# Extra TensorE matmuls into the spare columns of the `pv` PSUM bank inside `times_v`

A Trainium2 kernel in raw Bass, reviewed for correctness before it was run.

## The reference

~~~python
import numpy as np
import jax
import jax.numpy as jnp
def _softmax(x, axis=-1):
    return jax.nn.softmax(x, axis=axis)
def _gelu(x):
    return jax.nn.gelu(x, approximate=True)
def _silu(x):
    return jax.nn.silu(x)
def _sigmoid(x):
    return jax.nn.sigmoid(x)
def _layernorm(x, axis=-1, eps=1e-05):
    m = jnp.mean(x, axis=axis, keepdims=True)
    v = jnp.var(x, axis=axis, keepdims=True)
    return (x - m) / jnp.sqrt(v + eps)
def _scatter_add(tgt, idx, src, axis=0):
    return tgt.at[idx].add(src)
def _segment_sum(src, seg, n):
    return jax.ops.segment_sum(src, seg, n)
kernel_name = 'mk_xattn_ffn_d1_seqx_r4_112bde'
def setup_inputs(seed: int=0):
    np.random.seed(seed)
    _w = jnp.asarray
    def _rec_inputs():
        import jax
        import jax.numpy as jnp
        _rk = jax.random.key(seed)
        x = -0.0005207 + 1.001 * jax.random.normal(jax.random.fold_in(_rk, 1), (32, 128, 256), jnp.float32)
        _lenS = 128 - jax.random.randint(jax.random.fold_in(_rk, 7), (32,), 0, max(1, 128 // 4) + 1, jnp.int32)
        _lenS2 = 128 - jax.random.randint(jax.random.fold_in(_rk, 8), (32,), 0, max(1, 128 // 4) + 1, jnp.int32)
        _ctx_1024P = jax.random.normal(jax.random.fold_in(_rk, 11), (32, 16, 256), jnp.float32)
        _ctx_1024c = jax.random.dirichlet(jax.random.fold_in(_rk, 511), 0.3 * jnp.ones((16,), jnp.float32), (32, 128))
        _ctx_1024t = jnp.einsum('bsk,bkd->bsd', _ctx_1024c, _ctx_1024P)
        _ctx_1024t = _ctx_1024t * jax.lax.rsqrt(jnp.mean(jnp.square(_ctx_1024t)) + 1e-12) * 0.953939
        ctx_1024 = -0.000514642 + 1.00011 * (_ctx_1024t + 0.3 * jax.random.normal(jax.random.fold_in(_rk, 611), (32, 128, 256), jnp.float32))
        return (x, ctx_1024)
    x, ctx_1024 = _rec_inputs()
    def _L0_xattn_setup():
        import jax, jax.numpy as jnp
        import numpy as np
        B, S, E, NH = (1, 512, 256, 8)
        DH = E // NH
        EPS = 1e-06
        LN_EPS = 1e-05
        key = jax.random.key(seed)
        ks = jax.random.split(key, 8)
        q = jax.random.normal(ks[0], (B, S, E), dtype=jnp.float32)
        k = jax.random.normal(ks[1], (B, S, E), dtype=jnp.float32)
        v = jax.random.normal(ks[2], (B, S, E), dtype=jnp.float32)
        scale = 1.0 / np.sqrt(3 * E)
        igate_w = jax.random.normal(ks[3], (NH, 3 * E), dtype=jnp.float32) * scale
        igate_b = jax.random.normal(ks[4], (NH,), dtype=jnp.float32) * 0.1
        fgate_w = jax.random.normal(ks[5], (NH, 3 * E), dtype=jnp.float32) * scale
        fgate_b = jnp.linspace(3.0, 6.0, NH, dtype=jnp.float32)
        out_w = 1.0 + 0.1 * jax.random.normal(ks[6], (E,), dtype=jnp.float32)
        return {'q': q, 'k': k, 'v': v, 'igate_w': igate_w, 'igate_b': igate_b, 'fgate_w': fgate_w, 'fgate_b': fgate_b, 'out_w': out_w}
    _L0_xattn_all = _L0_xattn_setup()
    _L0_xattn_in = {k: v for k, v in _L0_xattn_all.items() if k in ('igate_w', 'igate_b', 'fgate_w', 'fgate_b', 'out_w')}
    del _L0_xattn_all
    def _L0_ffn_setup():
        import jax, jax.numpy as jnp
        import numpy as np
        TOP_K = 2
        key = jax.random.key(seed)
        ks = jax.random.split(key, 6)
        B, S, D, F, E = (2, 512, 256, 1024, 8)
        sd = 1.0 / np.sqrt(D)
        sf = 1.0 / np.sqrt(F)
        return {'x': jax.random.normal(ks[0], (B, S, D), jnp.float32), 'gate_w': jax.random.normal(ks[1], (D, E), jnp.float32) * sd, 'w1': jax.random.normal(ks[2], (E, D, F), jnp.float32) * sd, 'b1': jax.random.normal(ks[3], (E, F), jnp.float32) * 0.01, 'w2': jax.random.normal(ks[4], (E, F, D), jnp.float32) * sf, 'b2': jax.random.normal(ks[5], (E, D), jnp.float32) * 0.01}
    _L0_ffn_all = _L0_ffn_setup()
    _L0_ffn_in = {k: v for k, v in _L0_ffn_all.items() if k in ('gate_w', 'w1', 'b1', 'w2', 'b2')}
    del _L0_ffn_all
    return {'x': x, 'ctx_1024': ctx_1024, 'L0_xattn_igate_w': _L0_xattn_in['igate_w'], 'L0_xattn_igate_b': _L0_xattn_in['igate_b'], 'L0_xattn_fgate_w': _L0_xattn_in['fgate_w'], 'L0_xattn_fgate_b': _L0_xattn_in['fgate_b'], 'L0_xattn_out_w': _L0_xattn_in['out_w'], 'L0_ffn_gate_w': _L0_ffn_in['gate_w'], 'L0_ffn_w1': _L0_ffn_in['w1'], 'L0_ffn_b1': _L0_ffn_in['b1'], 'L0_ffn_w2': _L0_ffn_in['w2'], 'L0_ffn_b2': _L0_ffn_in['b2']}
def reference(x, ctx_1024, L0_xattn_igate_w, L0_xattn_igate_b, L0_xattn_fgate_w, L0_xattn_fgate_b, L0_xattn_out_w, L0_ffn_gate_w, L0_ffn_w1, L0_ffn_b1, L0_ffn_w2, L0_ffn_b2):
    import jax
    import jax.numpy as jnp
    def _L0_xattn_ref(q, k, v, igate_w, igate_b, fgate_w, fgate_b, out_w):
        import jax, jax.numpy as jnp
        import numpy as np
        B, S, E, NH = (1, 512, 256, 8)
        DH = E // NH
        EPS = 1e-06
        LN_EPS = 1e-05
        Bq, Sq, Eq = q.shape
        nh = igate_b.shape[0]
        dh = Eq // nh
        gi = jnp.concatenate([q, k, v], axis=-1)
        ig = (gi @ igate_w.T + igate_b).transpose(0, 2, 1)
        fg = (gi @ fgate_w.T + fgate_b).transpose(0, 2, 1)
        qh = q.reshape(Bq, Sq, nh, dh).transpose(0, 2, 1, 3)
        kh = k.reshape(Bq, Sq, nh, dh).transpose(0, 2, 1, 3)
        vh = v.reshape(Bq, Sq, nh, dh).transpose(0, 2, 1, 3)
        log_f = jax.nn.log_sigmoid(fg)
        cs = jnp.cumsum(log_f, axis=-1)
        diff = cs[..., :, None] - cs[..., None, :]
        mask = jnp.tril(jnp.ones((Sq, Sq), dtype=bool))
        log_fg_mat = jnp.where(mask, diff, -jnp.inf)
        log_D = log_fg_mat + ig[..., None, :]
        max_log_D = jnp.max(log_D, axis=-1, keepdims=True)
        D = jnp.exp(log_D - max_log_D)
        qk = jnp.einsum('bhsd,bhtd->bhst', qh, kh) / jnp.sqrt(jnp.float32(dh))
        C = qk * D
        normalizer = jnp.maximum(jnp.abs(C.sum(-1, keepdims=True)), jnp.exp(-max_log_D))
        h = jnp.einsum('bhst,bhtd->bhsd', C / (normalizer + EPS), vh)
        mean = h.mean(-1, keepdims=True)
        var = ((h - mean) ** 2).mean(-1, keepdims=True)
        hn = (h - mean) / jnp.sqrt(var + LN_EPS)
        hn = hn * out_w.reshape(nh, dh)[None, :, None, :]
        return hn.transpose(0, 2, 1, 3).reshape(Bq, Sq, Eq)
    def _L0_ffn_ref(x, gate_w, w1, b1, w2, b2):
        import jax, jax.numpy as jnp
        import numpy as np
        TOP_K = 2
        B, S, D = x.shape
        T = B * S
        xf = x.reshape(T, D)
        gate_scores = jax.nn.softmax(xf @ gate_w, axis=-1)
        topk_scores, topk_idx = jax.lax.top_k(gate_scores, TOP_K)
        topk_scores = topk_scores / jnp.sum(topk_scores, axis=-1, keepdims=True)
        h = jax.nn.gelu(jnp.einsum('td,edf->etf', xf, w1) + b1[:, None, :], approximate=False)
        y = jnp.einsum('etf,efd->etd', h, w2) + b2[:, None, :]
        tok = jnp.arange(T)
        y_sel = y[topk_idx.T, tok[None, :]]
        out = jnp.einsum('kt,ktd->td', topk_scores.T, y_sel)
        return out.reshape(B, S, D)
    x = x + _L0_xattn_ref(_layernorm(x, axis=-1), ctx_1024, ctx_1024, L0_xattn_igate_w, L0_xattn_igate_b, L0_xattn_fgate_w, L0_xattn_fgate_b, L0_xattn_out_w)
    x = x + _L0_ffn_ref(_layernorm(x, axis=-1), L0_ffn_gate_w, L0_ffn_w1, L0_ffn_b1, L0_ffn_w2, L0_ffn_b2)
    return x
_drawn_inputs = setup_inputs
def setup_inputs(seed=0):
    import zlib
    import numpy as np
    out = dict(_drawn_inputs(seed))
    spreads = {}
    factors = {'L0_xattn_igate_b': 64.0, 'L0_ffn_b1': 8.0, 'L0_ffn_b2': 8.0}
    for name, (base, spread) in spreads.items():
        noise = np.random.default_rng([zlib.crc32(name.encode()), seed]).standard_normal(out[name].shape)
        drawn = base * np.exp(spread * noise) if base else spread * noise
        out[name] = jnp.asarray(drawn.astype(out[name].dtype))
    for name, factor in factors.items():
        out[name] = (out[name] * factor).astype(out[name].dtype)
    return out
~~~

## The kernel before

This version passed the check below.

Parts that the change does not touch are left out, as marked.

~~~python
from contextlib import ExitStack
import concourse.bass as bass
from concourse import mybir
ALU = mybir.AluOpType
ACT = mybir.ActivationFunctionType
AX = mybir.AxisListType.X
F32 = mybir.dt.float32
F16 = mybir.dt.float16
BF16 = mybir.dt.bfloat16
I32 = mybir.dt.int32
P = 128
R = 2 * P
EPS = 1e-6
LN_EPS = 1e-5
BIG = 1e30
W_SCALE = 64.0
class Chain:
    def __init__(self, sem, per_step):
        self.sem, self.per_step, self.base, self.n = sem, per_step, 0, 0
    def begin(self, step, n=0):
        self.base, self.n = step * self.per_step, n
    def inc(self, ins):
# ... lines 23 to 31 left out
def build(nc, x, ctx_in, igate_w, igate_b, fgate_w, fgate_b, out_w, gate_w, w1, b1, w2, b2, out):
    NB, S, D = x.shape
    NH = igate_b.shape[0]
    DH = D // NH
    HG = P // DH
    KC = D // P
    NE, _, F = w1.shape
    FC = F // P
    SB = 4
    NSTEP = NB // SB
    T = NB * S
    G = SB * NH
    QK_SCALE = float(DH) ** -0.5
    assert S == P and D == KC * P and NH == KC * HG and NSTEP % 2 == 0
    NT = (2 * T + NE * (R - 1)) // R
    NBIG = max((2 * T - k * (P + 1)) // R + k for k in range(NE + 1))
    NV = 2 * NE
    REGION = T + R
    PAD_ROW = NE * REGION
    TABLE = PAD_ROW + R
    ROW = D + P // 8
    F_TOK, F_REV, F_DIFF, F_SECOND = D, D + 1, D + 2, D + 3
    LOOP_TURNS = (NBIG - 3) // 4
    HALVES = ((0, 0), (0, 1), (1, 0))
    DVE_NEXT, DVE_GATES, DVE_HERE, DVE_LAST, ACT_NEXT, ACT_HERE, ACT_LAST = 11, 2, 11, 8, 1, 1, 1
    DVE_CHOOSE, DVE_RECORDS = 10, 12
    DVE_SPLIT = 3
# ... lines 59 to 62 left out
    table = nc.dram_tensor("expert_rows", (TABLE, ROW), F32, kind="Internal").ap()
    w1_dram = w1.rearrange("e (k p) f -> (e k) p f", p=P)
    w2_dram = w2.rearrange("e (h c p) d -> (e h) p c d", h=2, p=P)
    NPIECE = NE * 4
    PW = 1024
    assert NPIECE == NB and F == PW and FC * D == 2 * PW
    with ExitStack() as ctx:
        def sb(name, shape, dt=F32):
            return ctx.enter_context(nc.sbuf_tensor(name, shape, dt))
        def sem(name):
            return ctx.enter_context(nc.semaphore(name))
# ... lines 74 to 82 left out
        E = sb("decay_slots", [P, SB, NH, P])
# ... lines 84 to 90 left out
        low = sb("low", [3 * G, 1])
        ident_h = sb("ident_bf16", [P, P], BF16)
        minus_h = sb("minus_ident_f16", [P, P], F16)
        never = sb("minus_big_above", [P, P], BF16)
        pick = sb("pick_head", [3 * G, G], BF16)
        unpick = sb("minus_pick_head", [3 * G, G], BF16)
# ... lines 97 to 173 left out
        ps_s = ctx.enter_context(nc.psum_tensor("scores", [P, HG, 512], F32))
        ps_h = ctx.enter_context(nc.psum_tensor("pv", [P, 512], F32))
        ps_m = ctx.enter_context(nc.psum_tensor("gate_bank", [P, 512], F32))
        ps_x = ctx.enter_context(nc.psum_tensor("route_bank", [P, 512], F32))
        ps_t = ctx.enter_context(nc.psum_tensor("turn_bank", [P, 512], F32))
# ... lines 179 to 266 left out
        SCATTERED = SB * 16
# ... lines 268 to 275 left out
        with nc.Block() as block:
            @block.sync
            def _(sp):
# ... lines 279 to 335 left out
                def clear(row):
                    sp.dma_start(table[row, :].rearrange("(b p) w -> p b w", p=P),
                                 zeros.unsqueeze(1).broadcast_to([P, R // P, ROW])).then_inc(s_clear, 16)
                consts()
                run_steps(body, sp)
# ... lines 341 to 350 left out
            def _(pool):
                pool.memset(ident[:, :], 0.0).then_inc(s_c0, 1)
                pool.memset(tri[:, :], 1.0).then_inc(s_c0, 1)
                pool.memset(tri_s[:, :], 1.0).then_inc(s_c0, 1)
                for zero in (ident_h, minus_h, never, pick, unpick):
                    pool.memset(zero[:, :], 0.0).then_inc(s_c0, 1)
                pool.wait_ge(s_c0, 8)
# ... lines 358 to 364 left out
                pool.memset(low[:, :], -3e38).then_inc(s_cp, 1)
                pool.affine_select(out=never[:, :], in_=never[:, :], compare_op=ALU.is_ge, fill=-BIG,
                                   base=0, pattern=[[1, P]], channel_multiplier=-1).then_inc(s_cp, 1)
                for to, one in ((ident_h, 1.0), (minus_h, -1.0)):
                    pool.affine_select(out=to[:, :], in_=to[:, :], compare_op=ALU.not_equal, fill=one,
                                       base=0, pattern=[[-1, P]], channel_multiplier=1).then_inc(s_cp, 1)
# ... lines 371 to 411 left out
            def _(act):
# ... lines 413 to 488 left out
                def h_out(step, j):
                    g = number(step)
                    act.wait_ge(s_pv, g * SB + j + 1)
                    if j == 0 and some(step, 1):
                        act.wait_ge(s_x1, g)
                    h = ps_h[:, 0:NH * (DH + 1)].rearrange("p (h e) -> p h e", h=NH)
                    act.activation(Hs[:, j, :, :], h, ACT.Copy)
                    act.activation(work[:, j, :].rearrange("p (h e) -> p h e", h=NH), h[:, :, 0:DH],
                                   ACT.Square).then_inc(s_hev, 1)
                def h_guess(step):
                    c_ah.begin(number(step))
                    rsqrt_guess(hv[:, :], hln[:, :], hy[:, :], c_ah, s_hve, s_hy, number(step) + 1)
                    c_ah.end()
                def x1_guess(step):
                    c_al.begin(number(step))
                    rsqrt_guess(ve2[:, :], lnv2[:, :], rs2[:, :], c_al, s_ve2, s_rs2, number(step) + 1)
                    c_al.end()
                def xf_turned(step, r):
                    g = number(step)
                    act.wait_ge(s_xt, g * (SB // 2) + r + 1)
                    if r == 0 and some(step, 1):
                        act.wait_ge(s_lg, g)
                    act.activation(xT[:, 0, 2 * r:2 * r + 2, :, :].rearrange("p j c t -> p (j c t)"), ps_x[:, :],
                                   ACT.Copy).then_inc(s_xe, 1)
                def second_gate(step):
                    act.wait_ge(s_m2, number(step) + 1)
                    act.activation(p2[:, :], m2[:, :], ACT.Exp, scale=1.0 / W_SCALE).then_inc(s_p2, 1)
                def body(last, step, nxt, after):
                    if step is not None:
                        weights_high(step, 3)
                    if last is not None:
                        x1_normed(last, 0)
                    if step is not None:
                        h_out(step, 1)
                    if last is not None:
                        x1_normed(last, 1)
                    if step is not None:
                        decay(step, 3, 1)
                    if after is not None:
                        next_guess(after)
                    if step is not None:
                        h_out(step, 2)
                    if last is not None:
                        x1_normed(last, 2)
                    if nxt is not None:
                        weights_high(nxt, 0)
                    if last is not None:
                        xf_turned(last, 0)
                        x1_normed(last, 3)
                    if after is not None:
                        next_normed(after, 0)
                    if step is not None:
                        h_out(step, 3)
                    if after is not None:
                        next_normed(after, 1)
                    if nxt is not None:
                        decay(nxt, 0, 0)
                    if after is not None:
                        next_normed(after, 2)
                    if last is not None:
                        xf_low(last, 0)
                    if after is not None:
                        turned(after, 0)
                        next_normed(after, 3)
                    if nxt is not None:
                        decay(nxt, 0, 1)
                    if after is not None:
                        turned(after, 1)
                    if last is not None:
                        xf_turned(last, 1)
                    if step is not None:
                        h_guess(step)
                    if after is not None:
                        q_low(after, 0)
                    if last is not None:
                        xf_low(last, 1)
                    if nxt is not None:
                        decay(nxt, 1, 0)
                        weights_high(nxt, 1)
                    if after is not None:
                        turned(after, 2)
                        q_low(after, 1)
                        turned(after, 3)
                    if nxt is not None:
                        decay(nxt, 1, 1)
                    if after is not None:
                        q_low(after, 2)
                        q_low(after, 3)
                    if nxt is not None:
                        decay(nxt, 2, 0)
                        decay(nxt, 2, 1)
                        exp_minus_max(nxt)
                    if last is not None:
                        second_gate(last)
                    if nxt is not None:
                        weights_high(nxt, 2)
                    if step is not None:
                        x1_guess(step)
                    if nxt is not None:
                        h_out(nxt, 0)
                    if after is not None:
                        log_sigmoid(after)
                    if nxt is not None:
                        decay(nxt, 3, 0)
                run_steps(body, act)
            @block.tensor
            def _(pe):
                pe.wait_ge(s_cp, 16)
                for n in range(2):
                    pe.wait_ge(s_pick[n], 3)
                def turn(step, j):
                    g = number(step)
                    pe.wait_ge(s_qn, g * SB + j + 1)
                    if j == 0:
                        pe.wait_ge(s_ctx, g * 16 + 16)
                    if some(step, 2):
                        pe.wait_ge(s_cm, g * SB - SB)
                    elif some(step, 1):
                        pe.wait_ge(s_ql, j + 1)
                    for c in range(KC):
                        pe.matmul(ps_s[:, j, c * P:(c + 1) * P], xin[:, j, c * P:(c + 1) * P], ident[:, :],
                                  is_transpose=True, start=(c == 0), stop=False)
                    for c in range(KC):
                        ins = pe.matmul(ps_s[:, j, (KC + c) * P:(KC + c + 1) * P], ctxb[:, j, c * P:(c + 1) * P],
                                        ident[:, :], is_transpose=True, start=False, stop=(c == KC - 1))
                    ins.then_inc(s_tq, 1)
                def q_left(step, j):
                    pe.wait_ge(s_te, number(step) * SB + j + 1)
                    pe.matmul(ps_s[:, j, :], minus_h[:, :], qkT[:, step[1], j, 0, :, :].rearrange("p c t -> p (c t)"),
                              start=False, stop=True, skip_group_check=True).then_inc(s_qs, 1)
                def xf_left(step, r):
                    pe.wait_ge(s_xe, number(step) * (SB // 2) + r + 1)
                    pe.matmul(ps_x[:, :], minus_h[:, :], xT[:, 0, 2 * r:2 * r + 2, :, :].rearrange("p j c t -> p (j c t)"),
                              start=False, stop=True, skip_group_check=True).then_inc(s_xs, 1)
                def decay_args(step, j, r):
                    g = number(step)
                    if j == 0 and r == 0:
                        pe.wait_ge(s_sp, g * 2 + 2)
                    if j + r or some(step, 1):
                        pe.wait_ge(s_ee, g * (2 * SB) + (2 * j + r))
                    first = j * NH + r * HG
                    pe.matmul(ps_t[:, :], parts[:, step[1], 0, :],
                              pick[:, first:first + HG].unsqueeze(2).broadcast_to([3 * G, HG, P]),
                              start=True, stop=False)
                    for u in range(HG):
                        pe.matmul(ps_t[:, u * P:(u + 1) * P],
                                  unpick[:, first + u:first + u + 1].broadcast_to([3 * G, P]),
                                  parts[:, step[1], 1, :], start=False, stop=False)
                    pe.matmul(ps_t[:, :], ident_h[:, :], never[:, :].unsqueeze(1).broadcast_to([P, HG, P]),
                              start=False, stop=True).then_inc(s_ar, 1)
                def gates(step):
                    g = number(step)
                    if some(step, 1):
                        pe.wait_ge(s_mld, g)
                    else:
                        turn_weights()
                        pe.wait_ge(s_cd, 1)
                    pe.wait_ge(s_ql, g * SB + SB)
                    for j in range(SB):
                        for c in range(2 * KC):
                            for n, (a, b) in enumerate(HALVES):
                                ins = pe.matmul(ps_m[:, j * 2 * NH:(j + 1) * 2 * NH], qkT[:, step[1], j, a, c, :],
                                                wg[:, b, c, :], start=(c == 0 and n == 0),
                                                stop=(c == 2 * KC - 1 and n == 2))
                    ins.then_inc(s_gt, 1)
                def log_f_sum(step):
                    g = number(step)
                    pe.wait_ge(s_ls, g + 1)
                    pe.matmul(ps_cs, tri[:, :], lsg[:, :, :].rearrange("p j h -> p (j h)"),
                              start=True, stop=True).then_inc(s_cs, 1)
                def turn_a(step):
                    g = number(step)
                    pe.wait_ge(s_a, g + 1)
                    pe.transpose(ps_aT, acol[:, :, :].rearrange("p r g -> p (r g)"), ident[:, :]).then_inc(s_aT, 1)
                def turn_max(step):
                    g = number(step)
                    pe.wait_ge(s_run, g + 1)
                    pe.sem_inc(s_held, 1)
                    pe.transpose(ps_ab, runs[2 * G:, 1, :], ident[2 * G:3 * G, 2 * G:3 * G]).then_inc(s_ab, 1)
                def scores(step, j):
                    g = number(step)
                    if j == 0:
                        turned = 1 if isinstance(g, int) and g == NSTEP - 1 else 2
                        pe.wait_ge(s_ql, g * SB + turned * SB)
                    if j or some(step, 1):
                        pe.wait_ge(s_cm, g * SB + j)
                    for u in range(KC):
                        for n, (a, b) in enumerate(HALVES):
                            for k in range(HG):
                                r = slice(DH * k, DH * k + DH)
                                ins = pe.matmul(ps_s[:, k, u * P:(u + 1) * P], qkT[r, step[1], j, a, KC + u, :],
                                                qkT[r, step[1], j, b, u, :], start=(n == 0), stop=(n == 2))
                    ins.then_inc(s_s, 1)
                def times_v(step, j):
                    g = number(step)
                    if j == 0:
                        pe.wait_ge(s_vc, g + 1)
                    pe.wait_ge(s_cm, g * SB + j + 1)
                    if j or some(step, 1):
                        pe.wait_ge(s_hev, g * SB + j)
                    for u in range(KC):
                        for k in range(HG):
                            h = u * HG + k
                            ins = pe.matmul(ps_h[:, h * (DH + 1):(h + 1) * (DH + 1)], E[:, j, k * KC + u, :],
                                            vaug[:, step[1], j, h, :], start=True, stop=True)
                    ins.then_inc(s_pv, 1)
                def turn_xf(step, r):
                    g = number(step)
                    pe.wait_ge(s_xf, g * SB + 2 * r + 2)
                    if r:
                        pe.wait_ge(s_xl, g * (SB // 2) + r)
                    elif some(step, 1):
                        pe.wait_ge(s_rec, g)
                    else:
                        pe.wait_ge(s_cd, 1)
                    for j in range(2):
                        for c in range(KC):
                            ins = pe.matmul(ps_x[:, (j * KC + c) * P:(j * KC + c + 1) * P],
                                            xfn[:, step[1], 2 * r + j, c * P:(c + 1) * P], ident[:, :],
                                            is_transpose=True, start=(j == 0 and c == 0), stop=(j == 1 and c == KC - 1))
                    ins.then_inc(s_xt, 1)
                def logits(step):
                    g = number(step)
                    pe.wait_ge(s_xl, g * (SB // 2) + SB // 2)
                    for j in range(SB):
                        for c in range(KC):
                            for n, (a, b) in enumerate(HALVES):
                                ins = pe.matmul(ps_log[:, j, :], xT[:, a, j, c, :], gw[:, b, c, :],
                                                start=(c == 0 and n == 0), stop=(c == KC - 1 and n == 2))
                    ins.then_inc(s_lg, 1)
                def ranks(step):
                    g = number(step)
                    pe.wait_ge(s_mk, g + 1)
                    chosen = mask[:, :, :].rearrange("p j e -> p (j e)")
                    pe.matmul(ps_rank, tri_s[:, :], chosen, start=True, stop=False)
                    for d in range(1, SB):
                        pe.matmul(ps_rank[:, d * NE:], ones[:, :], chosen[:, 0:(SB - d) * NE], start=False,
                                  stop=(d == SB - 1))
                    for j in range(SB):
                        ins = pe.matmul(ps_tot, ones[:, :], mask[:, j, :], start=(j == 0), stop=(j == SB - 1))
                    ins.then_inc(s_rk, 1)
                def turn_weights():
                    pe.wait_ge(s_const, 16 * (2 * HG + 5))
                    for c in range(3 * KC):
                        ins = pe.transpose(ps_x[:, 16 * c:16 * c + 16], wraw[:, c * P:(c + 1) * P],
                                           ident[0:2 * NH, 0:2 * NH])
                    ins = pe.transpose(ps_x[:, 256:256 + NE * FC], b1raw, ident[0:NE * FC, 0:NE * FC])
                    ins.then_inc(s_wt, 1)
                def body(last, step, nxt, after):
                    if step is not None:
                        scores(step, 3)
                        times_v(step, 2)
                    if nxt is not None:
                        turn_a(nxt)
                    if last is not None:
                        turn_xf(last, 0)
                    if step is not None:
                        times_v(step, 3)
                    if nxt is not None:
                        decay_args(nxt, 0, 0)
                    if after is not None:
                        turn(after, 0)
                    if last is not None:
                        xf_left(last, 0)
                    if after is not None:
                        turn(after, 1)
                    if nxt is not None:
                        decay_args(nxt, 0, 1)
                    if last is not None:
                        turn_xf(last, 1)
                    if after is not None:
                        q_left(after, 0)
                    if nxt is not None:
                        decay_args(nxt, 1, 0)
                    if last is not None:
                        xf_left(last, 1)
                    if after is not None:
                        turn(after, 2)
                        q_left(after, 1)
                    if last is not None:
                        logits(last)
                    if after is not None:
                        turn(after, 3)
                    if nxt is not None:
                        decay_args(nxt, 1, 1)
                    if after is not None:
                        q_left(after, 2)
                    if nxt is not None:
                        turn_max(nxt)
                    if after is not None:
                        q_left(after, 3)
                    if nxt is not None:
                        decay_args(nxt, 2, 0)
                        scores(nxt, 0)
                    if after is not None:
                        gates(after)
                    if nxt is not None:
                        decay_args(nxt, 2, 1)
                        scores(nxt, 1)
                        times_v(nxt, 0)
                    if last is not None:
                        ranks(last)
                    if nxt is not None:
                        decay_args(nxt, 3, 0)
                        scores(nxt, 2)
                        times_v(nxt, 1)
                    if after is not None:
                        log_f_sum(after)
                    if nxt is not None:
                        decay_args(nxt, 3, 1)
                run_steps(body, pe)
            @block.vector
            def _(dve):
                dve.wait_ge(s_cp, 16)
                def refine(c, var, y, t):
                    c.link(dve, dve.tensor_tensor(t, y, y, ALU.mult))
                    c.link(dve, dve.scalar_tensor_tensor(out=t, in0=t, scalar=-0.5, in1=var, op0=ALU.mult, op1=ALU.mult))
                    c.link(dve, dve.scalar_tensor_tensor(out=y, in0=t, scalar=1.5, in1=y, op0=ALU.add, op1=ALU.mult))
                def stats(c, src, parts, mean_var, var_eps, ready):
                    for j in range(SB):
                        c.inc(dve.bn_stats(parts[:, j, :], src[:, j, :]))
                    c.wait(dve)
                    dve.sem_inc(s_held, 1)
                    for j in range(SB):
                        c.inc(dve.bn_aggr(mean_var[:, j, :], parts[:, j, :]))
                    c.wait(dve)
                    dve.tensor_scalar(var_eps[:, :], mean_var[:, :, 1], LN_EPS, None, ALU.add).then_inc(ready, 1)
                def next_stats(step):
                    c_dn.begin(number(step))
                    dve.wait_ge(s_x, (number(step) + 1) * 16)
                    stats(c_dn, xin[:, :, :], st, mv, ve, s_ve)
                    c_dn.end(8)
                def next_norm(step):
                    g = number(step)
                    dve.wait_ge(s_rs, g + 1)
                    c_dn.begin(g, 8)
                    refine(c_dn, ve[:, :], rs[:, :], nt1[:, :])
                    dve.scalar_tensor_tensor(out=nb[:, :], in0=mv[:, :, 0], scalar=-1.0, in1=rs[:, :],
                                             op0=ALU.mult, op1=ALU.mult).then_inc(s_nb, 1)
                    c_dn.end()
                def centre_v(step):
                    ctx_h = ctxb[:, :, :].rearrange("p j (h e) -> p (j h) e", h=NH)
                    vs = vsum[:, :, :].rearrange("p j h -> p (j h)")
                    dve.wait_ge(s_ctx, (number(step) + 1) * 16)
                    if some(step, 2):
                        dve.wait_ge(s_pv, number(step) * SB - SB)
                    dve.tensor_reduce(vs, ctx_h, AX, ALU.add).then_inc(s_vs, 1)
                    dve.wait_ge(s_vs, number(step) + 1)
                    v = vaug[:, step[1], :, :, :].rearrange("p j h e -> p (j h) e")[:, :, 0:DH]
                    dve.scalar_tensor_tensor(out=v, in0=vs.unsqueeze(2).broadcast_to([P, G, DH]), scalar=-1.0 / DH,
                                             in1=ctx_h, op0=ALU.mult, op1=ALU.add).then_inc(s_vc, 1)
                def gate_bias(step):
                    g = number(step)
                    c_dg.begin(g)
                    f = gs[:, :, 1, :]
                    if not some(step, 1):
                        constants()
                    dve.wait_ge(s_gt, g + 1)
                    bias = gbias[:, :, :].rearrange("p a h -> p (a h)").unsqueeze(1).broadcast_to([P, SB, 2 * NH])
                    c_dg.link(dve, dve.scalar_tensor_tensor(
                        out=gs[:, :, :, :].rearrange("p j a h -> p j (a h)"),
                        in0=ps_gate.rearrange("p j a h -> p j (a h)"), scalar=1.0 / W_SCALE, in1=bias,
                        op0=ALU.mult, op1=ALU.add))
                    dve.scalar_tensor_tensor(out=nabs[:, :, :], in0=f, scalar=-1.0, in1=f, op0=ALU.mult,
                                             op1=ALU.min).then_inc(s_na, 1)
                def log_f(step):
                    g = number(step)
                    f = gs[:, :, 1, :]
                    dve.wait_ge(s_ln, g + 1)
                    dve.scalar_tensor_tensor(out=lsg[:, :, :], in0=f, scalar=0.0, in1=lsg[:, :, :], op0=ALU.min,
                                             op1=ALU.subtract).then_inc(s_ls, 1)
                def next_a(step):
                    g = number(step)
                    dve.wait_ge(s_cs, g + 1)
                    if some(step, 1):
                        dve.wait_ge(s_aT, g)
                    c_dg.begin(g, 1)
                    c_dg.inc(dve.tensor_copy(csb[:, :], ps_cs))
                    for r in range(3):
                        ins = dve.tensor_tensor(acol[:, r, :].rearrange("p (j h) -> p j h", j=SB), gs[:, :, 0, :],
                                                ps_cs.rearrange("p (j h) -> p j h", j=SB), ALU.subtract)
                    ins.then_inc(s_a, 1)
                def running_max(step):
                    g = number(step)
                    dve.wait_ge(s_aT, g + 1)
                    if some(step, 1):
                        dve.wait_ge(s_ab, g)
                        dve.wait_ge(s_sp, g * 2)
                    dve.tensor_copy(runs[:, 0, :], ps_aT).then_inc(s_ac, 1)
                    dve.tensor_tensor_scan(runs[:, 1, :], ps_aT, low[:, :].broadcast_to([3 * G, P]), -3e38, ALU.max,
                                           ALU.max).then_inc(s_run, 1)
                def split(step):
                    g, c = number(step), c_ds
                    c.begin(g)
                    dve.wait_ge(s_run, g + 1)
                    dve.wait_ge(s_ac, g + 1)
                    if some(step, 2):
                        dve.wait_ge(s_ar, (g * SB - SB) * 2)
                    to = parts[:, step[1], :, :]
                    c.link(dve, dve.tensor_copy(to, runs[:, :, :]))
                    left = runs[0:2 * G, :, :]
                    c.link(dve, dve.tensor_tensor(left, left, to[0:2 * G, :, :], ALU.subtract))
                    c.link(dve, dve.tensor_copy(mid[:, :, :], left))
                    dve.tensor_copy(to[0:G, :, :], mid[0:G, :, :]).then_inc(s_sp, 1)
                    dve.tensor_tensor(to[G:2 * G, :, :], runs[G:2 * G, :, :], mid[G:2 * G, :, :],
                                      ALU.subtract).then_inc(s_sp, 1)
# ... lines 895 to 941 left out
                def h_scaled(step):
# ... lines 943 to 948 left out
                    h = Hs[:, :, :, :].rearrange("p j h e -> p (j h) e")[:, :, 0:DH]
                    dve.tensor_tensor(sq, h, hy[:, :].unsqueeze(2).broadcast_to([P, G, DH]), ALU.mult).then_inc(s_ho, 1)
                    c.end()
                def h_weighted(step):
                    dve.wait_ge(s_ho, number(step) + 1)
                    dve.tensor_tensor(work[:, :, :], work[:, :, :],
                                      outw[:, :].unsqueeze(1).broadcast_to([P, SB, D]), ALU.mult).then_inc(s_hw, 1)
                def x1_of(step):
                    g = number(step)
# ... lines 958 to 973 left out
                def wide(ap):
                    return ap.unsqueeze(2).broadcast_to([P, SB, NE])
                def choose(step):
                    g, c = number(step), c_cho
# ... lines 978 to 996 left out
                def records(step):
# ... lines 998 to 1009 left out
                    c.link(dve, dve.tensor_tensor(rsum[:, :, :], ps_rank.rearrange("p (j e) -> p j e", j=SB),
                                                  fill[:, :].unsqueeze(1).broadcast_to([P, SB, NE]), ALU.add))
                    c.inc(dve.tensor_tensor(fill[:, :], fill[:, :], ps_tot, ALU.add))
                    for oh, t in ((oh1, tmp1), (oh2, tmp2)):
# ... lines 1014 to 1117 left out
                c.link(dve, dve.tensor_tensor_scan(endf[:, 0:NV], ntf[:, 0:NV], zer[:, 0:NV], 0.0, ALU.add, ALU.add))
                jw = jf[:, :].unsqueeze(2).broadcast_to([P, NT, NV])
                ew, nw, dw = (a[:, 0:NV].unsqueeze(1).broadcast_to([P, NT, NV]) for a in (endf, ntf, deltaf))
                sw = dstopf[:, 0:NV].unsqueeze(1).broadcast_to([P, NT, NV])
                wide_t = ctxb[:, :, :].rearrange("p j d -> p (j d)")[:, 0:NT * NV].rearrange("p (t v) -> p t v", v=NV)
                c.link(dve, dve.tensor_tensor(cmpf[:, :, :], jw, ew, ALU.is_ge))
# ... lines 1124 to 1142 left out
        SLOT = (R // P) * ROW
# ... lines 1144 to 1153 left out
        ps_xt = ps_t
        ps_y = (ps_h, ps_m)
        FQ = FC // 4
        s_gx = [sem(f"rows_in{k}") for k in range(4)]
# ... lines 1158 to 1182 left out
        def run_turns(eng, turn):
            turn(Turn(0, 0), True, NT)
            with eng.Fori(0, LOOP_TURNS) as i:
                for u in range(1, 5):
# ... lines 1187 to 1365 left out
_INS = ["x", "ctx_1024", "L0_xattn_igate_w", "L0_xattn_igate_b", "L0_xattn_fgate_w", "L0_xattn_fgate_b",
        "L0_xattn_out_w", "L0_ffn_gate_w", "L0_ffn_w1", "L0_ffn_b1", "L0_ffn_w2", "L0_ffn_b2"]
def kernel(**inputs):
# ... lines 1369 to 1373 left out
    for name in _INS:
        a = np.ascontiguousarray(inputs[name])
        arrays[f"in_{name}"] = a
        args.append(nc.dram_tensor(f"in_{name}", a.shape, mybir.dt.from_np(a.dtype), kind="ExternalInput").ap())
    shape = arrays["in_x"].shape
    args.append(nc.dram_tensor("out_rows", shape, F32, kind="ExternalOutput").ap())
# ... lines 1380 to 1383 left out
~~~

## The change

The attention-times-values stage issues many narrow 33-column matmuls, which leave the PE array lightly used. The change interleaves a wider bf16 matmul after every second head, using the constants `ident_h` and `never` that are already resident, so that the array stays busy and its clock stays up. The results go to columns 272 to 511 of the `pv` bank. The head outputs occupy only columns 0 to 263, so no used value is touched.

~~~diff
--- before.py
+++ after.py
@@ -690,8 +690,11 @@
                         for k in range(HG):
                             h = u * HG + k
                             ins = pe.matmul(ps_h[:, h * (DH + 1):(h + 1) * (DH + 1)], E[:, j, k * KC + u, :],
                                             vaug[:, step[1], j, h, :], start=True, stop=True)
+                            if k % 2:
+                                pe.matmul(ps_h[:, P + P + 16:512], ident_h[:, :],
+                                          never[:, 0:120].unsqueeze(1).broadcast_to([P, 2, 120]), start=True, stop=True)
                     ins.then_inc(s_pv, 1)
                 def turn_xf(step, r):
                     g = number(step)
                     pe.wait_ge(s_xf, g * SB + 2 * r + 2)
~~~

## The check

The check is the build for the chip, then a run in the instruction-level simulator with its race detector on. The run must end, and the outputs must be finite and agree with the reference within bounds. The ways it can end:

A. it passes
B. a data race: two accesses to the same memory (SBUF, PSUM or DRAM) that nothing orders, a PSUM bank conflict among them
C. a semaphore race: a wait that different increments can meet, or an increment or clear that is not ordered with a wait and can change what the wait sees
D. deadlock or hang: instructions wait on each other for ever, whether the build finds the cycle, the simulator stops, or the run times out
E. NaN or inf turns up in an output or on the way
F. wrong values: finite, but they differ from the reference by more than the check allows
G. a read of memory that was never written or still holds another tile's data, or an access out of bounds
H. the build refuses the kernel: no space, an operand or instruction that the hardware rules do not allow, or a check of the builder such as low-precision accumulation
I. the chip stops the program with an error

## The review, before the run

**Shapes and operands.** The output `ps_h[:, P + P + 16:512]` is columns 272..511, which is 240 columns. The moving operand `never[:, 0:120].unsqueeze(1).broadcast_to([P, 2, 120])` is also 240. `decay_args` already pairs a flat PSUM output with a broadcast `never` and the same `ident_h`, so the form builds. Both operands are bf16 and the output is fp32 inside one 2 KiB bank. Safe.

**Constants.** `pe.wait_ge(s_cp, 16)` at the top of the PE stream covers `ident_h` and `never`. `decay_args` reads them before the first `times_v`. Safe.

**Values.** The heads use `NH * (DH + 1) = 8 * 33 = 264` columns, so 272..511 do not overlap them. ACT reads only `ps_h[:, 0:NH * (DH + 1)]`. The product is 0 or -1e30, which is finite, and nothing visible reads it. Safe.

**Written-bits.** `start=True` on the extra matmul clears the bits of the whole bank, but not its data. Every head matmul is a complete group with `start=True, stop=True`, so no partial sum is open. Head matmuls already cleared each other's bits before the change. Safe.

**Other tenants of the bank.** The waits place the other small outputs elsewhere. `turn_a`, `turn_max` and `log_f_sum` follow the DVE reads of the gate bank, and `turn_xf` waits on `s_rec` for the route bank. In the second phase `ps_y` reuses `ps_h`, with PE writing in program order. Probably safe, although the aliases' declarations are not shown.

**Semaphore counts.** The result of the new matmul is not stored in `ins`. `s_pv` still gets exactly one increment per call, and ACT waits for `g * SB + j + 1`. Counts are unchanged, with no deadlock and no semaphore race.

**Entry to the bank.** Before `times_v(j)` writes, PE waits `s_hev >= g * SB + j`. That increment sits on the ACT `Square`, the second of the two reads of `ps_h`. All eight head matmuls and the four extra ones follow this wait. Safe.

**Exit from the bank.** This place deserves the least trust. With `KC = 2` and `HG = 4`, the extra matmul runs at k = 1 and 3 for u = 0 and 1. The last iteration is u = 1, k = 3. There `ins` becomes the head-7 matmul, and one more extra matmul is then issued. Only afterwards does `ins.then_inc(s_pv, 1)` run, and it attaches to the head-7 matmul.

The increment therefore fires when head 7 completes, with one 240-column write to the same bank still to come. In-order completion on PE covers the first three extra matmuls, but not the fourth.

ACT passes `act.wait_ge(s_pv, g * SB + j + 1)` and starts `act.activation(Hs[:, j, :, :], h, ACT.Copy)` on all 128 partitions of the bank, then `Square`. The trailing matmul must load 128 weight columns (about 107 ns) and stream 240 columns (100 to 200 ns). ACT needs at least 220 ns to read 264 columns, so the two can overlap in time.

The bytes are disjoint, but the Trainium skill's PSUM page says a TensorE write and a ScalarE read of one bank and quadrant collide even at disjoint columns. Ordering must be by bank.

No later event rescues it in every case. On the first step, `times_v(nxt, 0)` is followed on PE by `decay_args(nxt, 3, 0)` with its `s_ar` increment. ACT runs `h_out(nxt, 0)` before `decay(nxt, 3, 0)`, and `last` is None, so no `ranks` result can order it through DVE. For j = 3, the next PE increment is `s_ar` from `decay_args(nxt, 0, 0)`, and ACT's `decay(nxt, 0, 0)` also comes after `h_out(step, 3)`.

Before the change the incremented matmul was the last write to the bank, so this hazard is new. The remaining doubt is whether the detector compares banks or only bytes. A byte-only check would let it pass with correct values.

Chances: A 14%, B 80%, C 1%, D 1%, E 1%, F 1%, G 1%, H 1%, I 0%.

Forecast: B.

## The result

The version failed with a data race.

~~~text
PsumBankConflict: PSUM bank conflict (core 0): Activation READ(pv) and the earlier PE WRITE(pv) both use PSUM bank 4, partitions 0-31, and nothing orders them: the earlier instruction is PE instruction #242 and engine Activation is only synchronized with PE instructions through #241. Two engines may not access one 2048-byte PSUM bank within the same 32-partition quadrant at the same time, reads included and whether or not their bytes overlap (here partitions 0-127 on PE and 0-127 on Activation): the bank is one single-ported RAM per partition and the hardware does not arbitrate. On trn2 the NEFF runs to completion and NRT reports TRAINIUM_NC_ERROR_TYPE_PSUM_COLLISION (NRT_EXEC_COMPLETED_WITH_ERR, code 1004), a colliding read can return corrupted data and a colliding Activation or DVE write is mostly dropped; measured for every pairing of a PE write, an Activation read or write and a DVE read or write in one block, clean across quadrants and across banks. Order the two with a semaphore wait, or put them on different banks. (neuron-cc's scheduler fences such pairs, in a pass concourse does not run; Tile serializes the accesses to each PSUM bank.)
Prior Instruction I-1863 :  PE Matmult out=[dt.float32@pv_set+272:[[512, 128], [1, 240]]] in=[dt.bfloat16@minus_big_above_set:[[128, 128], [0, 2], [1, 120]], dt.bfloat16@ident_bf16_set:[[128, 128], [1, 128]]] start_tensor_calc=True stop_tensor_calc=True tile_size=(128, 128) tile_position=(0, 0) 
Current Instruction I-844 : ACT Activation wait:S[pv_ready]>=1 out=[dt.float32@h_slots_set:[[1056, 128], [1, 264]]] in=[dt.float32@pv_set:[[512, 128], [1, 264]], 0, 1, 0] func=ActivationFunctionType.Copy 
~~~

## The repair

A later version passed the same check. Against the failing version:

~~~diff
--- before.py
+++ after.py
@@ -683,23 +683,23 @@
                     g = number(step)
                     if j == 0:
                         pe.wait_ge(s_vc, g + 1)
                     pe.wait_ge(s_cm, g * SB + j + 1)
                     if j or some(step, 1):
                         pe.wait_ge(s_hev, g * SB + j)
                     for u in range(KC):
                         for k in range(HG):
                             h = u * HG + k
+                            if k % 2 == 0:
+                                pe.matmul(ps_h[:, P + P + 16:512], ident_h[:, :],
+                                          never[:, 0:120].unsqueeze(1).broadcast_to([P, 2, 120]), start=True, stop=True)
                             ins = pe.matmul(ps_h[:, h * (DH + 1):(h + 1) * (DH + 1)], E[:, j, k * KC + u, :],
                                             vaug[:, step[1], j, h, :], start=True, stop=True)
-                            if k % 2:
-                                pe.matmul(ps_h[:, P + P + 16:512], ident_h[:, :],
-                                          never[:, 0:120].unsqueeze(1).broadcast_to([P, 2, 120]), start=True, stop=True)
                     ins.then_inc(s_pv, 1)
                 def turn_xf(step, r):
                     g = number(step)
                     pe.wait_ge(s_xf, g * SB + 2 * r + 2)
                     if r:
                         pe.wait_ge(s_xl, g * (SB // 2) + r)
                     elif some(step, 1):
                         pe.wait_ge(s_rec, g)
                     else:
~~~

## Why

The fault lies in which matmul carries the semaphore increment. In `times_v`, the failing version sets `ins` from the head matmul, then under `if k % 2:` issues an extra matmul into the same bank without storing its result. After both loops, `ins.then_inc(s_pv, 1)` attaches to the last head matmul.

With `KC = D // P` equal to 2 and `HG = P // DH` equal to 4, the extra matmul runs at k = 1 and k = 3 for u = 0 and u = 1, four times per call. The last iteration is u = 1, k = 3. Head 7 is written and later receives the increment, and the fourth extra matmul follows it on PE. The first three extras precede head 7, so its completion covers them. The fourth is not covered by this call's increment of `s_pv`, the one that ACT waits for.

The tool message shows this pair. The prior instruction writes `pv_set+272` with 240 columns from `minus_big_above_set` and `ident_bf16_set`, which can only be the added matmul. The reader is an ACT Copy of 264 columns that waits for `S[pv_ready]>=1`. That matches `act.wait_ge(s_pv, g * SB + j + 1)` with g = 0 and j = 0, and the output at the start of `h_slots_set` agrees with `Hs[:, 0, :, :]`.

ACT is synchronized with PE through #241, and the conflicting write is #242. So #241 fits head 7 with its increment, and #242 is the extra matmul directly after it. Columns 272 to 511 and columns 0 to 263 share no byte, but both lie in PSUM bank 4 and touch the same quadrants. The rule is about the bank, not the bytes.

The repair moves the extra matmul in front of the head matmul and changes the condition to `k % 2 == 0`. There are still four extras per call, now before heads 0, 2, 4 and 6. Head 7 is again the last write to the bank and carries the increment. PE matmuls complete in program order, as the Trainium skill's TensorE page states, so `s_pv` now covers every write of the call. This cures the fault rather than silencing the check.

On the other side, the first extra still comes after `pe.wait_ge(s_hev, g * SB + j)`, so it cannot start while ACT reads the previous slot.

The repair changes two things, position and parity. Read alone, each would suffice: extras at k = 1 and 3 placed before the head matmul, or extras at k = 0 and 2 placed after it, both leave head 7 last. Neither was run alone. Storing the extra matmul's result in `ins` would also put the increment on the last write (not run). The operands, the column range and the flags of the extra matmul are the same in both versions, so the cure lies in the order of issue alone.

The run stopped at the first conflict, for j = 0 of the first step. It does not show whether later calls would also conflict. For those, an increment from a later PE instruction might order ACT in some cases, and several of the functions involved are left out above. It does not show the values the failing version would have produced either.

## On a chip

Yes, it can do harm. The Trainium skill's PSUM page reports that a TensorE write and a ScalarE read of one bank and quadrant, disjoint columns included, raise `PSUM_COLLISION` (status 1004) and can give wrong reads. Whether the two overlap on a given run depends on timing that nothing above measures, though the extra matmul is queued directly behind the one that releases ACT.

## The review in hindsight

The review was right, and it named the exact instruction pair. The deciding step was to work out the last iteration, u = 1 and k = 3, and to see that the increment "attaches to the head-7 matmul" with "one more extra matmul" behind it. It then applied the bank rule instead of the disjoint columns, and it looked for a later PE increment that could order ACT before `h_out(nxt, 0)`. That is the call the tool reported.

One step was weaker than the rest. The estimates of 107 ns, 100 to 200 ns and 220 ns argue that the accesses overlap in time, but the checker's message rests only on missing order, "only synchronized with PE instructions through #241". The forecast did not need them. The 14% kept for a byte-only check was a doubt about the tool, and the result settles that it compares banks.

## What to carry to other kernels

When an instruction is added near the end of a producer group, find which instruction carries the completion increment and check that no access to the same PSUM bank comes after it on that engine before that engine waits for the reader to finish. Work out the last loop iteration by hand, because a conditional inside the loop decides what is issued last. Disjoint columns do not make a bank safe: between engines, order is needed per 2 KiB bank and 32-partition quadrant, for reads as well as writes.
